# A change to a kernel

A Trainium2 kernel in Tile for eight cores. Each change is traced through the code before it is run; then its result is given, and at the end why.

## The inputs

From the reference program:

~~~python
kernel_name = 'mk_seq_postln_d2_jaxref_r4_633cd6'
~~~

The reference program's inputs, by name, type and shape, before any split over the cores:

~~~text
L0_attn_x: bfloat16 [4, 1024, 256]
L0_attn_A: bfloat16 [16]
L0_attn_W_b: bfloat16 [16, 256]
L0_attn_b_b: bfloat16 [16]
L0_attn_W_c: bfloat16 [256, 16]
L0_attn_b_c: bfloat16 [256]
L0_attn_D: bfloat16 [256]
L0_attn_W_t: bfloat16 [1, 256]
L0_attn_b_t: bfloat16 [1]
L0_attn_W_o: bfloat16 [256, 256]
L0_attn_b_o: bfloat16 [256]
L0_ffn_Wg: bfloat16 [256, 8]
L0_ffn_W1: bfloat16 [8, 256, 512]
L0_ffn_b1: bfloat16 [8, 512]
L0_ffn_W2: bfloat16 [8, 512, 256]
L0_ffn_b2: bfloat16 [8, 256]
L1_attn_ln_w: bfloat16 [256]
L1_attn_ln_b: bfloat16 [256]
L1_attn_W_qkv: bfloat16 [256, 768]
L1_attn_b_qkv: bfloat16 [768]
L1_attn_W_proj: bfloat16 [256, 256]
L1_attn_b_proj: bfloat16 [256]
L1_ffn_w_gate: bfloat16 [704, 256]
L1_ffn_w_up: bfloat16 [704, 256]
L1_ffn_w_down: bfloat16 [256, 704]
~~~

## The kernel

This version passes the check below.

~~~python
from concourse import mybir
import concourse.bass as bass
dt = mybir.dt
BF, F32, I32, FR, H16 = dt.bfloat16, dt.float32, dt.int32, dt.float32r, dt.float16
AF = mybir.ActivationFunctionType
ALU = mybir.AluOpType
AX = mybir.AxisListType
G8 = [list(range(8))]
ALLAX = ("core_a", "core_b", "hbm")
def input_shard_spec():
    return {
        "L0_attn_x": (("core_a", "core_b"), None, None),
        "L1_ffn_w_gate": (ALLAX, None),
        "L1_ffn_w_up": (ALLAX, None),
        "L1_ffn_w_down": (ALLAX, None),
    }
def kernel(tc, ins, outs):
    nc = tc.nc
    V, S, GP, PE, SY = nc.vector, nc.scalar, nc.gpsimd, nc.tensor, nc.sync
    out = outs[0]
    from contextlib import ExitStack
    with ExitStack() as es:
        cst = es.enter_context(tc.tile_pool(name="cst", bufs=1))
        rvp = es.enter_context(tc.tile_pool(name="rvp", bufs=2))
        sm = es.enter_context(tc.tile_pool(name="sm", bufs=4))
        psS = es.enter_context(tc.tile_pool(name="psS", bufs=2, space=bass.MemoryType.PSUM))
        psG = es.enter_context(tc.tile_pool(name="psG", bufs=3, space=bass.MemoryType.PSUM))
        psO = es.enter_context(tc.tile_pool(name="psO", bufs=1, space=bass.MemoryType.PSUM))
        dr = es.enter_context(tc.tile_pool(name="dr", bufs=1, space=bass.MemoryType.DRAM))
        cnt = [0]
        def ct(shape, dtype=BF, name=None):
            cnt[0] += 1
            return cst.tile(shape, dtype, name=name or f"c{cnt[0]}")
        def gps(shape, dtype=F32):
            return psG.tile(shape, dtype, name="g", tag="g")
        es1 = ExitStack()
        s1 = es1.enter_context(tc.tile_pool(name="s1", bufs=1))
        def st1(shape, dtype=BF, name=None):
            return s1.tile(shape, dtype, name=name)
        pidv = V.partition_id()
        half_off = (pidv % 2) * 512
        partner = (pidv // 2) * 2 + 1 - (pidv % 2)
        ENG = mybir.EngineType
        early = ExitStack()
        early.enter_context(tc.manual_schedule(engines={ENG.PE, ENG.Activation, ENG.DVE, ENG.Pool}))
        xb = st1([128, 8, 256], name="xb")
        xin = ins["L0_attn_x"][0].rearrange("(j p) d -> p j d", p=128)
        SY.dma_start(out=xb[:, 0:4], in_=xin[:, 0:4])
        SY.dma_start(out=xb[:, 4:8], in_=xin[:, 4:8])
        identf = ct([128, 128], F32, name="identf")
        GP.memset(identf[:], 0.0)
        GP.affine_select(out=identf[:], in_=identf[:], compare_op=ALU.not_equal, fill=1.0, base=0,
                         pattern=[[-1, 128]], channel_multiplier=1)
        pexp = ct([128, 3], F32, name="pexp")
        V.memset(pexp[:, 0:2], -0.5)
        V.memset(pexp[:, 2:3], 0.5)
        wbt = st1([64, 256], name="wbt")
        V.memset(wbt[:], 0.0)
        wcb = st1([128, 2, 33], name="wcb")
        V.memset(wcb[:], 0.0)
        e32 = ct([1, 33], name="e32")
        V.memset(e32[:], 0.0)
        V.memset(e32[:, 32:33], 1.0)
        wz = ct([128, 512], name="wz")
        V.memset(wz[:], 0.5)
        ident = ct([128, 128], name="ident")
        V.tensor_copy(ident[:], identf[:])
        mask = ct([128, 2], F32, name="mask")
        V.tensor_reduce(out=mask[:], in_=identf[:].rearrange("p (g a j) -> p a g j", a=2, j=16), op=ALU.add, axis=AX.XY)
        warm = ct([128, 1], F32, name="warm")
        S.activation(warm[:], pexp[:, 0:1], AF.Exp)
        S.dma_start(out=wbt[0:16, :], in_=ins["L0_attn_W_b"][:, :])
        S.dma_start(out=wbt[32:48, :], in_=ins["L0_attn_W_t"][:, :].to_broadcast([16, 256]))
        wo = st1([128, 2, 256], name="wo")
        wg = ct([128, 2, 8], name="wg")
        Dt = ct([128, 2], name="Dt")
        At = ct([16, 1], name="At")
        btt = ct([16, 1], name="btt")
        bbr = ct([1, 16], name="bbr")
        bor = ct([1, 256], name="bor")
        lnw = ct([128, 2], name="lnw")
        lnb = ct([128, 2], name="lnb")
        with nc.allow_non_contiguous_dma(reason="small vectors"):
            SY.dma_start(out=bbr[:], in_=ins["L0_attn_b_b"][:].rearrange("(o p) -> o p", o=1))
            SY.dma_start(out=At[:], in_=ins["L0_attn_A"][:].rearrange("(p o) -> p o", o=1))
            SY.dma_start(out=btt[:], in_=ins["L0_attn_b_t"][:].rearrange("(p o) -> p o", o=1).to_broadcast([16, 1]))
            SY.dma_start(out=wo[:], in_=ins["L0_attn_W_o"][:, :].rearrange("(k p) d -> p k d", p=128))
            SY.dma_start(out=Dt[:], in_=ins["L0_attn_D"][:].rearrange("(k p) -> p k", p=128))
            SY.dma_start(out=bor[:], in_=ins["L0_attn_b_o"][:].rearrange("(o p) -> o p", o=1))
            SY.dma_start(out=wcb[:, :, 0:16], in_=ins["L0_attn_W_c"][:, :].rearrange("(k p) n -> p k n", p=128))
            SY.dma_start(out=wcb[:, :, 32:33], in_=ins["L0_attn_b_c"][:].rearrange("(k p o) -> p k o", p=128, o=1))
            SY.dma_start(out=wg[:], in_=ins["L0_ffn_Wg"][:, :].rearrange("(k p) e -> p k e", p=128))
            b1n = ct([32, 128], name="b1n")
            SY.dma_start(out=b1n[:], in_=ins["L0_ffn_b1"][:, :].rearrange("e (t p) -> (e t) p", p=128))
            w1 = cst.tile([128, 8, 2, 512], BF, name="w1", tag="w1")
            w2 = ct([128, 8, 4, 256], name="w2")
            for e in range(8):
                SY.dma_start(out=w1[:, e], in_=ins["L0_ffn_W1"][e].rearrange("(k p) h -> p k h", p=128))
                SY.dma_start(out=w2[:, e], in_=ins["L0_ffn_W2"][e].rearrange("(k p) d -> p k d", p=128))
                if e == 1:
                    b2t = ct([8, 256], name="b2t")
                    SY.dma_start(out=b2t[:], in_=ins["L0_ffn_b2"][:, :])
            SY.dma_start(out=lnw[:], in_=ins["L1_attn_ln_w"][:].rearrange("(k p) -> p k", p=128))
            SY.dma_start(out=lnb[:], in_=ins["L1_attn_ln_b"][:].rearrange("(k p) -> p k", p=128))
        wqkv = ct([128, 2, 768], name="wqkv")
        SY.dma_start(out=wqkv[:], in_=ins["L1_attn_W_qkv"][:, :].rearrange("(k p) c -> p k c", p=128))
        bqn = ct([6, 128], name="bqn")
        SY.dma_start(out=bqn[:], in_=ins["L1_attn_b_qkv"][:].rearrange("(t p) -> t p", p=128))
        wpn = ct([128, 2, 256], name="wpn")
        wpj = ins["L1_attn_W_proj"]
        SY.dma_start(out=wpn[:], in_=wpj[:, :].rearrange("(k p) c -> p k c", p=128))
        bpr = ct([1, 256], name="bpr")
        SY.dma_start(out=bpr[:], in_=ins["L1_attn_b_proj"][:].rearrange("(o p) -> o p", o=1))
        fw = ct([128, 3, 176], name="fw")
        for i, nm in enumerate(("gate", "up", "down")):
            src = ins["L1_ffn_w_" + nm][:, :].flatten().rearrange("(p f) -> p f", p=128)
            SY.dma_start(out=fw[:, i, :], in_=src)
        ones = ct([1, 512], name="ones")
        GP.memset(ones[:], 1.0)
        ha = st1([33, 512], FR, name="ha")
        GP.memset(ha[:].bitcast(F32), 0.0)
        GP.memset(ha[32:33, :].bitcast(F32), 1.0)
        def keep_warm(n, cols=512):
            for _ in range(n):
                d = gps([128, 512])
                PE.matmul(d[:, 0:cols], wz[:, 0:128], wz[:, 0:cols], start=True, stop=True)
        xT = st1([128, 2, 1024], name="xT")
        wbT = st1([128, 2, 64], name="wbT")
        woT = st1([128, 2, 256], name="woT")
        asc = ct([16, 2], F32, name="asc")
        bth = ct([16, 1], F32, name="bth")
        th = st1([16, 1024], F32, name="th")
        dec = st1([16, 1024], F32, name="dec")
        hs = st1([16, 1024], F32, name="hs")
        xts = []
        for hf in range(2):
            pt = psS.tile([128, 2, 512], BF, name="S", tag="S")
            for k in range(2):
                for j in range(4):
                    PE.transpose(pt[:, k, j * 128:(j + 1) * 128], xb[:, hf * 4 + j, k * 128:(k + 1) * 128], ident[:])
            if hf == 0:
                V.tensor_copy(xT[:, :, 0:512], pt[:])
                pw = gps([128, 2, 64], BF)
                for k in range(2):
                    PE.transpose(pw[:, k, :], wbt[:, k * 128:(k + 1) * 128], ident[0:64, 0:64])
                V.tensor_copy(wbT[:], pw[:])
                V.tensor_scalar(bth[:], btt[:], 0.5, None, ALU.mult)
                V.tensor_scalar(asc[:, 0:1], At[:], 0.495, None, ALU.mult)
                V.tensor_scalar(asc[:, 1:2], At[:], 0.505, None, ALU.mult)
            else:
                S.copy(xT[:, :, 512:1024], pt[:])
        pbs = []
        for hf in range(2):
            hsl = slice(hf * 512, (hf + 1) * 512)
            pb = gps([64, 512])
            PE.matmul(pb[:], wbT[:, 0, :], xT[:, 0, hsl], start=True, stop=False)
            PE.matmul(pb[0:16, :], bbr[:], ones[:], start=False, stop=False)
            PE.matmul(pb[:], wbT[:, 1, :], xT[:, 1, hsl], start=False, stop=True)
            S.activation(th[:, hsl], pb[32:48, :], AF.Tanh, bias=bth[:], scale=0.5)
            S.activation(dec[:, hsl], th[:, hsl], AF.Exp, bias=asc[:, 1:2], scale=asc[:, 0:1])
            pbs.append(pb)
            if hf == 0:
                pt = psS.tile([128, 2, 256], BF, name="S", tag="S")
                for k in range(2):
                    for m in range(2):
                        PE.transpose(pt[:, k, m * 128:(m + 1) * 128], wo[:, m, k * 128:(k + 1) * 128], ident[:])
        xTo = st1([128, 2, 512], FR, name="xTo")
        V.tensor_copy(xTo[:], xT[:, :, bass.ds(half_off, 512)])
        V.tensor_copy(woT[:], pt[:])
        Df = ct([128, 2], F32, name="Df")
        V.tensor_copy(Df[:], Dt[:])
        woD = st1([128, 2, 256], FR, name="woD")
        for k in range(2):
            V.tensor_scalar(woD[:, k], woT[:, k], Df[:, k:k + 1], None, ALU.mult)
        for k in range(2):
            GP.tensor_tensor(woD[:, k, k * 128:(k + 1) * 128], woD[:, k, k * 128:(k + 1) * 128], identf[:], ALU.add)
        V.tensor_tensor_scan(hs[:, 0:512], dec[:, 0:512], pbs[0][0:16, :], 0.0, ALU.mult, ALU.add)
        V.tensor_tensor_scan(hs[:, 512:1024], dec[:, 512:1024], pbs[1][0:16, :], hs[:, 511:512], ALU.mult, ALU.add)
        r2p = psO.tile([33, 256], F32, name="O", tag="O")
        for k in range(2):
            PE.matmul(r2p[:], wcb[:, k, :], woT[:, k, :], start=(k == 0), stop=False)
        PE.matmul(r2p[:], e32[:], bor[:], start=False, stop=True)
        R2 = st1([33, 256], FR, name="R2")
        S.copy(R2[:], r2p[:])
        V.tensor_copy(ha[0:16, :], hs[:, bass.ds(half_off, 512)])
        def ln_stats(src, nm, double=False):
            st = sm.tile([128, 6], F32, name="st", tag="st")
            V.bn_stats(st[:], src)
            mv = sm.tile([128, 2], F32, name="mv", tag="mv")
            V.bn_aggr(mv[:], st[:])
            if not double:
                ve = sm.tile([128, 1], F32, name="ve", tag="ve")
                V.tensor_scalar(ve[:], mv[:, 1:2], 1e-5, None, ALU.add)
                rs = sm.tile([128, 1], F32, name="rs", tag="rs")
                GP.tensor_tensor(rs[:], ve[:], pexp[:, 0:1], ALU.pow)
                return mv, rs
            ve = sm.tile([128, 3], F32, name="ve3", tag="ve3")
            V.tensor_scalar(ve[:, 0:1], mv[:, 1:2], 1e-5, None, ALU.add)
            V.tensor_scalar(ve[:, 1:3], mv[:, 1:2].to_broadcast([128, 2]), 1.0 + 1e-5, 1e-10, ALU.mult, ALU.add)
            rs = sm.tile([128, 3], F32, name="rs3", tag="rs3")
            GP.tensor_tensor(rs[:], ve[:], pexp[:], ALU.pow)
            return mv, rs
        acc = ct([128, 4, 256], F32, name="acc")
        x1T = ct([128, 2, 512], name="x1T")
        yps = []
        for hf in range(2):
            yp = psS.tile([128, 2, 256], F32, name="S", tag="S")
            for tt in range(2):
                tsl = slice((hf * 2 + tt) * 128, (hf * 2 + tt + 1) * 128)
                for k in range(2):
                    PE.matmul(yp[:, tt, :], xTo[:, k, tsl], woD[:, k, :], start=(tt == 0 and k == 0), stop=False)
            yps.append(yp)
        b1T = ct([128, 32], F32, name="b1T")
        pt = gps([128, 32], BF)
        PE.transpose(pt[:], b1n[:], ident[0:32, 0:32])
        S.copy(b1T[:], pt[:])
        keep_warm(2)
        lnv = []
        for hf in range(2):
            yp = yps[hf]
            for tt in range(2):
                tsl = slice((hf * 2 + tt) * 128, (hf * 2 + tt + 1) * 128)
                PE.matmul(yp[:, tt, :], ha[:, tsl], R2[:], start=False, stop=(tt == 1))
            mv = sm.tile([128, 2, 2], F32, name="mv2", tag="mv2")
            ve = sm.tile([128, 2], F32, name="ve2", tag="ve2")
            for tt in range(2):
                st = sm.tile([128, 6], F32, name="st", tag="st")
                V.bn_stats(st[:], yp[:, tt, :])
                V.bn_aggr(mv[:, tt, :], st[:])
            V.tensor_scalar(ve[:], mv[:, :, 1], 1e-5, None, ALU.add)
            rs = sm.tile([128, 2], F32, name="rs2", tag="rs2")
            GP.tensor_tensor(rs[:], ve[:], pexp[:, 0:2], ALU.pow)
            lnv.append((mv, rs))
        def ln1(hf):
            mv, rs = lnv[hf]
            pt = gps([128, 2, 2, 128])
            for tt in range(2):
                t = hf * 2 + tt
                V.tensor_scalar(acc[:, t, :], yps[hf][:, tt, :], mv[:, tt, 0:1], rs[:, tt:tt + 1], ALU.subtract, ALU.mult)
                for k in range(2):
                    PE.transpose(pt[:, k, tt, :], acc[:, t, k * 128:(k + 1) * 128], identf[:])
            S.copy(x1T[:, :, hf * 256:(hf + 1) * 256].rearrange("p k (t c) -> p k t c", t=2), pt[:])
        keep_warm(5)
        ln1(0)
        ln1(1)
        es1.close()
        wk = es.enter_context(tc.tile_pool(name="wk", bufs=2, reuse_waits="tile"))
        scr = ct([128, 4, 8], F32, name="scr")
        sT = ct([8, 512], name="sT")
        def router(hf):
            lp = gps([128, 2, 8])
            for tt in range(2):
                tsl = slice((hf * 2 + tt) * 128, (hf * 2 + tt + 1) * 128)
                for k in range(2):
                    PE.matmul(lp[:, tt, :], x1T[:, k, tsl], wg[:, k, :], start=(k == 0), stop=(k == 1))
            yield
            lg = sm.tile([128, 2, 8], F32, name="lg", tag="lg")
            V.tensor_copy(lg[:], lp[:])
            t8 = sm.tile([128, 2, 8], F32, name="t8", tag="t8")
            for tt in range(2):
                V.max(t8[:, tt, :], lg[:, tt, :])
            nm = sm.tile([128, 2], F32, name="nm", tag="nm")
            V.tensor_scalar(nm[:], t8[:, :, 0], -1.0, None, ALU.mult)
            ee = sm.tile([128, 2, 8], F32, name="ee", tag="ee")
            for tt in range(2):
                S.activation(ee[:, tt, :], lg[:, tt, :], AF.Exp, bias=nm[:, tt:tt + 1])
            yield
            se = sm.tile([128, 2, 8], F32, name="se", tag="se")
            den = sm.tile([128, 2], F32, name="den", tag="den")
            for tt in range(2):
                V.scalar_tensor_tensor(se[:, tt, :], lg[:, tt, :], t8[:, tt, 1:2], ee[:, tt, :], ALU.is_ge, ALU.mult,
                                       accum_out=den[:, tt:tt + 1])
            rd = sm.tile([128, 2], F32, name="rd", tag="rd")
            V.reciprocal(rd[:], den[:])
            V.tensor_tensor(scr[:, 2 * hf:2 * hf + 2, :], se[:], rd[:].unsqueeze(2).to_broadcast([128, 2, 8]), ALU.mult)
            sb = sm.tile([128, 2, 8], BF, name="sb", tag="sb")
            V.tensor_copy(sb[:], scr[:, 2 * hf:2 * hf + 2, :])
            yield
            pt = gps([8, 2, 128], BF)
            for tt in range(2):
                PE.transpose(pt[:, tt, :], sb[:, tt, :], ident[:])
            V.tensor_copy(sT[:, hf * 256:(hf + 1) * 256], pt[:].rearrange("p a b -> p (a b)"))
            yield
            bp = gps([128, 2, 256])
            for tt in range(2):
                t = hf * 2 + tt
                PE.matmul(bp[:, tt, :], sT[:, t * 128:(t + 1) * 128], b2t[:], start=True, stop=True)
            V.tensor_tensor(acc[:, 2 * hf:2 * hf + 2, :], bp[:], acc[:, 2 * hf:2 * hf + 2, :], ALU.add)
        def moe(hf):
            csl = slice(hf * 256, (hf + 1) * 256)
            def h_half(e, i):
                if hf == 0 and i == 0:
                    hp = psS.tile([128, 2, 256], F32, name="S", tag="S")
                else:
                    hp = gps([128, 2, 256])
                hT = wk.tile([128, 2, 256], BF, name=f"hT{i}", tag=f"hT{i}", bufs=3)
                for a in range(2):
                    ht = 2 * i + a
                    for k in range(2):
                        PE.matmul(hp[:, a, :], w1[:, e, k, ht * 128:(ht + 1) * 128], x1T[:, k, csl], start=(k == 0), stop=(k == 1))
                for a in range(2):
                    ht = 2 * i + a
                    bias = b1T[:, e * 4 + ht:e * 4 + ht + 1]
                    if i == 0:
                        S.activation(hT[:, a, :], hp[:, a, :], AF.Relu, bias=bias)
                    else:
                        V.tensor_scalar(hT[:, a, :], hp[:, a, :], bias, 0.0, ALU.add, ALU.max)
                return hT
            def y(e, hTs):
                yp = gps([128, 2, 256])
                for tt in range(2):
                    for ht in range(4):
                        PE.matmul(yp[:, tt, :], hTs[ht // 2][:, ht % 2, tt * 128:(tt + 1) * 128], w2[:, e, ht, :],
                                  start=(ht == 0), stop=(ht == 3))
                for tt in range(2):
                    t = hf * 2 + tt
                    V.scalar_tensor_tensor(acc[:, t, :], yp[:, tt, :], scr[:, t, e:e + 1], acc[:, t, :], ALU.mult, ALU.add)
            prev = None
            for e in range(8):
                h0 = h_half(e, 0)
                yield
                h1 = h_half(e, 1)
                yield
                if prev is not None:
                    y(e - 1, prev)
                    yield
                prev = (h0, h1)
            y(7, prev)
            yield
        lnf = ct([128, 4], F32, name="lnf")
        wq = ct([128, 2, 768], H16, name="wq")
        bqT = ct([128, 6], F32, name="bqT")
        bvb = ct([128, 2], name="bvb")
        crow = ct([1, 256], name="crow")
        def attn_prep():
            V.tensor_copy(lnf[:, 0:2], lnw[:])
            V.tensor_copy(lnf[:, 2:4], lnb[:])
            GP.tensor_copy(wq[:], wqkv[:])
            pt = gps([128, 6], BF)
            PE.transpose(pt[:], bqn[:], ident[0:6, 0:6])
            V.tensor_copy(bqT[:], pt[:])
            V.tensor_copy(bvb[:], pt[:, 4:6])
            V.tensor_scalar(bqm[:], bqT[:, 0:2], 0.25, None, ALU.mult)
            GP.memset(QT[0][:].bitcast(F32), 0.0)
        def crow_prep():
            cp = gps([1, 256])
            for m in range(2):
                PE.matmul(cp[:], bvb[:, m:m + 1], wpn[:, m, :], start=(m == 0), stop=False)
            PE.matmul(cp[:], ones[:, 0:1], bpr[:], start=False, stop=True)
            V.tensor_copy(crow[:], cp[:])
        def quant_steps(src, dst, n, tg, eng, mul=V):
            nbuf = 1 if tg == "w" else 2
            nb = n // 16
            b3 = lambda ap: ap.rearrange("p (a b) -> p a b", b=16)
            am = wk.tile([128, nb], F32, name="am" + tg, tag="am" + tg, bufs=nbuf)
            V.tensor_reduce(out=am[:], in_=b3(src), op=ALU.max, axis=AX.X, apply_absolute_value=True)
            yield
            sc = wk.tile([128, nb], F32, name="sc" + tg, tag="sc" + tg, bufs=nbuf)
            V.tensor_scalar(sc[:], am[:], 1.0 / 6.0, 1e-12, ALU.mult, ALU.max)
            iv = wk.tile([128, nb], F32, name="iv" + tg, tag="iv" + tg, bufs=nbuf)
            V.reciprocal(iv[:], sc[:])
            yield
            xn = wk.tile([128, n], F32, name="xn" + tg, tag="xn" + tg, bufs=nbuf)
            V.tensor_tensor(b3(xn[:]), b3(src), iv[:].unsqueeze(2).to_broadcast([128, nb, 16]), ALU.mult)
            yield
            mg = wk.tile([128, n], F32, name="mg" + tg, tag="mg" + tg, bufs=nbuf)
            V.tensor_scalar(mg[:].bitcast(I32), xn[:].bitcast(I32), 0x7FFFFFFF, None, ALU.bitwise_and)
            V.tensor_scalar(mg[:], mg[:], 1.25, 4194304.0, ALU.max, ALU.mult)
            eng.tensor_tensor(xn[:], xn[:], mg[:], ALU.add)
            q = wk.tile([128, n], BF, name="q" + tg, tag="q" + tg, bufs=nbuf)
            eng.tensor_tensor(q[:], xn[:], mg[:], ALU.subtract)
            yield
            mul.tensor_tensor(b3(dst), b3(q[:]), sc[:].unsqueeze(2).to_broadcast([128, nb, 16]), ALU.mult)
        def quant(src, dst, n, tg, eng=GP, mul=V):
            for _ in quant_steps(src, dst, n, tg, eng, mul):
                pass
        wT = ct([128, 8, 544], name="wT")
        def ffn_prep():
            fq = ct([128, 528], name="fq")
            yield from quant_steps(fw[:].rearrange("p a b -> p (a b)"), fq[:], 528, "w", GP)
            dq = dr.tile([3, 88 * 256], BF, name="dq")
            SY.dma_start(out=dq[:].rearrange("a (p f) -> p a f", p=128), in_=fq[:].rearrange("p (a f) -> p a f", a=3))
            gu = ct([88, 2, 256], name="gu")
            SY.dma_start(out=gu[:], in_=dq[0:2, :].rearrange("a (p f) -> p a f", p=88))
            dn = ct([32, 704], name="dn")
            SY.dma_start(out=dn[:], in_=dq[2:3, :].rearrange("a (p f) -> (a p) f", p=32))
            ws = ct([128, 544], name="ws")
            GP.memset(ws[:, 512:544], 0.0)
            yield
            pt = gps([128, 2, 2, 88], BF)
            for a in range(2):
                for k in range(2):
                    PE.transpose(pt[:, a, k, :], gu[:, a, k * 128:(k + 1) * 128], ident[0:88, 0:88])
            V.tensor_copy(ws[:, 0:352].rearrange("p (a k j) -> p a k j", a=2, k=2), pt[:])
            yield
            pt = gps([128, 6, 32], BF)
            for k in range(6):
                w = 128 if k < 5 else 64
                PE.transpose(pt[0:w, k, :], dn[:, k * 128:k * 128 + w], ident[0:32, 0:32])
            V.tensor_copy(ws[:, 352:512].rearrange("p (k j) -> p k j", k=5), pt[:, 0:5, :])
            V.tensor_copy(ws[0:64, 512:544], pt[0:64, 5, :])
            with tc.collective(replica_groups=G8, shared_outs=[wT[:]], sems=1) as cc:
                (recv,) = cc.sems
                cc.remote_dma_broadcast_einops(wT[:], ws[:], remote_sem=recv, repeat="R p f -> S p R f")
                cc.wait_inc(recv, 16, acquire=[wT[:]])
        zn = ct([128, 4, 256], F32, name="zn")
        zc = ct([128, 4], F32, name="zc")
        KT = ct([128, 2, 1024], FR, name="KT")
        QT = [ct([128, 2, 8, 256], FR, name="QT"), None]
        qst = [None, None]
        Va = ct([128, 8, 16, 32], name="Va")
        GP.memset(Va[:], 0.0)
        GP.memset(Va[:, :, :, 16:17], 1.0)
        identr = ct([128, 128], FR, name="identr")
        GP.tensor_copy(identr[:], identf[:])
        znT = [ct([128, 2, 256], H16, name=f"znT{h}") for h in range(2)]
        evp = es.enter_context(tc.tile_pool(name="evp", bufs=1))
        ev = [None, None]
        oacc = ct([128, 4, 512], FR, name="oacc")
        def ln2(hf):
            mv = sm.tile([128, 2, 2], F32, name="mv2", tag="mv2")
            ve = sm.tile([128, 2, 3], F32, name="ve3", tag="ve3")
            rs = sm.tile([128, 2, 3], F32, name="rs3", tag="rs3")
            for tt in range(2):
                st = sm.tile([128, 6], F32, name="st", tag="st")
                V.bn_stats(st[:], acc[:, hf * 2 + tt, :])
                V.bn_aggr(mv[:, tt, :], st[:])
            V.tensor_scalar(ve[:, :, 1:3], mv[:, :, 1:2].to_broadcast([128, 2, 2]), 1.0 + 1e-5, 1e-10, ALU.mult, ALU.add)
            GP.tensor_tensor(rs[:, :, 1], ve[:, :, 1], pexp[:, 0:2], ALU.pow)
            V.tensor_scalar(ve[:, :, 0], mv[:, :, 1], 1e-5, None, ALU.add)
            yield
            pt = gps([128, 2, 256])
            for tt in range(2):
                t = hf * 2 + tt
                V.tensor_scalar(zn[:, t, :], acc[:, t, :], mv[:, tt, 0:1], rs[:, tt, 1:2], ALU.subtract, ALU.mult)
                for k in range(2):
                    PE.transpose(pt[:, k, tt * 128:(tt + 1) * 128], zn[:, t, k * 128:(k + 1) * 128], identf[:])
            for k in range(2):
                V.tensor_scalar(znT[hf][:, k, :], pt[:, k, :], lnf[:, k:k + 1], lnf[:, 2 + k:3 + k], ALU.mult, ALU.add)
            ev[hf] = evp.tile([128, 8, 512], H16, name="ev", tag="ev")
            with tc.collective(replica_groups=G8, shared_outs=[ev[hf][:]], sems=1) as cc:
                (recv,) = cc.sems
                cc.remote_dma_broadcast_einops(ev[hf][:], znT[hf][:].rearrange("p k t -> p (k t)"), remote_sem=recv,
                                               repeat="R p f -> S p R f")
                cc.wait_inc(recv, 16, acquire=[ev[hf][:]])
            GP.tensor_tensor(rs[:, :, 0:3:2], ve[:, :, 0:3:2], pexp[:, 0:3:2].unsqueeze(1).to_broadcast([128, 2, 2]), ALU.pow)
            GP.tensor_tensor(zc[:, 2 * hf:2 * hf + 2], rs[:, :, 0], rs[:, :, 2], ALU.mult)
            GP.tensor_scalar(zc[:, 2 * hf:2 * hf + 2], zc[:, 2 * hf:2 * hf + 2], 2.0, None, ALU.mult)
            yield
        bqm = ct([128, 2], F32, name="bqm")
        def kv(src, blk, act=False):
            kp = gps([128, 2, 256])
            for m in range(2):
                for k in range(2):
                    PE.matmul(kp[:, m, :], wq[:, k, 256 + m * 128:256 + (m + 1) * 128], src[:, k, :], start=(k == 0), stop=(k == 1))
            V.tensor_copy(KT[:, :, blk * 256:(blk + 1) * 256], kp[:])
            vp = gps([128, 2, 256])
            for tt in range(2):
                for k in range(2):
                    PE.matmul(vp[:, tt, :], src[:, k, tt * 128:(tt + 1) * 128], wq[:, k, 512:768], start=(k == 0), stop=(k == 1))
            vo = Va[:, 2 * blk:2 * blk + 2, :, 0:16]
            if act:
                S.copy(vo, vp[:].rearrange("p t (h d) -> p t h d", d=16))
            else:
                V.tensor_copy(vo, vp[:].rearrange("p t (h d) -> p t h d", d=16))
        def qprep():
            QT[1] = cst.tile([128, 2, 8, 256], FR, name="QTb", tag="w1")
            GP.memset(QT[1][:].bitcast(F32), 0.0)
        def qproj(hf, m, act=False):
            if m == 0:
                qst[hf] = cst.tile([128, 2, 256], FR, name="qst", tag="qst")
            qp = gps([128, 256])
            for k in range(2):
                PE.matmul(qp[:], wq[:, k, m * 128:(m + 1) * 128], znT[hf][:, k, :], start=(k == 0), stop=(k == 1))
            qo = qst[hf][:, m, :]
            if act:
                S.activation(qo, qp[:], AF.Identity, bias=bqm[:, m:m + 1], scale=0.25)
            else:
                V.tensor_scalar(qo, qp[:], bqT[:, m:m + 1], 0.25, ALU.add, ALU.mult)
            if m == 1:
                for h in range(8):
                    rows = slice(16 * h, 16 * h + 16)
                    SY.dma_start(out=QT[hf][rows, :, h, :].bitcast(F32), in_=qst[hf][rows, :, :].bitcast(F32))
        def job(ss, qo, qn, kts, first):
            nk = 256 // qn
            n = len(kts)
            return [dict(s=s_, ss=ss, qo=qo, qn=qn, kts=kts[g:g + nk], first=first, start=(g == 0), stop=(g + nk >= n))
                    for s_ in ss for g in range(0, n, nk)]
        def att_s(u):
            m, pr = u["s"] // 2, u["s"] % 2
            qo, qn = u["qo"], u["qn"]
            sp = psS.tile([128, 2, 512], F32, name="S", tag="S")
            nh = 512 // qn
            for b in range(2):
                j, h0 = (b, 4 * pr) if qn == 128 else (0, 4 * pr + 2 * b)
                kt = u["kts"][j]
                PE.matmul(sp[:, b, :], KT[:, m, kt * 128:(kt + 1) * 128], QT[qo // 256][:, m, h0:h0 + nh, qo % 256:qo % 256 + qn],
                          start=True, stop=True)
            P = wk.tile([128, 2, 512], BF, name="P", tag="P", bufs=6)
            S.activation(P[:], sp[:], AF.Exp, bias=-40.0)
            u["P"] = P
        curop = [None]
        def att_pv(u):
            s_, qn, qo = u["s"], u["qn"], u["qo"]
            ss = u["ss"]
            if u["start"] and s_ == ss[0]:
                curop[0] = psO.tile([128, len(ss), qn], F32, name="O", tag="O")
            op = curop[0][:, s_ - ss[0], :]
            for j, kt in enumerate(u["kts"]):
                for c in range(4):
                    b, o = (j, c * qn) if qn == 128 else (c // 2, (c % 2) * qn)
                    PE.matmul(op[32 * c:32 * c + 32], Va[:, kt, 4 * s_ + c, :], u["P"][:, b, o:o + qn],
                              start=(u["start"] and j == 0), stop=(u["stop"] and j == len(u["kts"]) - 1),
                              tile_position=(0, 32 * c))
            if u["stop"] and s_ == ss[-1]:
                ov = oacc[:, ss[0]:s_ + 1, qo:qo + qn]
                if u["first"]:
                    V.tensor_copy(ov, curop[0][:])
                else:
                    V.tensor_tensor(ov, curop[0][:], ov, ALU.add)
                return True
            return False
        pend = []
        hold = [0]
        def step(u):
            att_s(u)
            pend.append(u)
            hold[0] -= 1
            for _ in range(2):
                if len(pend) > 2 and hold[0] < 0 and att_pv(pend.pop(0)):
                    hold[0] = 2
        def units(hf, kts, first):
            return [u for ss in ((0, 1), (2, 3)) for u in job(ss, hf * 256, 256, kts, first)]
        def drain():
            while pend:
                att_pv(pend.pop(0))
        def run(g, n=10 ** 9):
            for _ in range(n):
                if next(g, "end") == "end":
                    return
        yout = ct([128, 4, 258], name="yout")
        GP.memset(yout[:, :, 256:258], 0.0)
        flg = ct([128, 4, 8], F32, name="flg")
        def tail(t, fast=False, check=True, last=False):
            lag = (2, 1, 8, 1, 2, 6, 4, 1) if last else (3, 2, 8, 2, 3, 6, 3, 2)
            po = gps([128, 16, 17])
            for s_ in range(4):
                PE.matmul(po[:, 4 * s_:4 * s_ + 4, :], oacc[:, s_, t * 128:(t + 1) * 128],
                          identr[:].rearrange("p (c d) -> p c d", d=32)[:, :, 0:17], start=(s_ == 0), stop=(s_ == 3))
            rl = sm.tile([128, 16], F32, name="rl", tag="rl")
            V.reciprocal(rl[:], po[:, :, 16])
            msa = wk.tile([128, 256], BF, name="msa", tag="msa")
            V.tensor_tensor(msa[:].rearrange("p (h d) -> p h d", d=16), po[:, :, 0:16],
                            rl[:].unsqueeze(2).to_broadcast([128, 16, 16]), ALU.mult)
            if check:
                lc = sm.tile([128, 16], F32, name="lc", tag="lc")
                V.tensor_scalar(lc[:], po[:, :, 16], 1e-30, 1e33, ALU.max, ALU.min)
                okc = sm.tile([128, 1], F32, name="okc", tag="okc")
                V.scalar_tensor_tensor(lc[:], lc[:], 1.0, po[:, :, 16], ALU.mult, ALU.is_equal, accum_out=okc[:])
                V.tensor_copy(yout[:, t, 256:257], okc[:])
            yield lag[0]
            pt = gps([128, 2, 128], BF)
            for k in range(2):
                PE.transpose(pt[:, k, :], msa[:, k * 128:(k + 1) * 128], ident[:])
            msT = wk.tile([128, 2, 128], BF, name="msT", tag="msT")
            V.tensor_copy(msT[:], pt[:])
            yield lag[1]
            pp = gps([128, 256])
            for m in range(2):
                PE.matmul(pp[:], msT[:, m, :], wpn[:, m, :], start=(m == 0), stop=False)
            PE.matmul(pp[:], ones[:, 0:128], crow[:], start=False, stop=True)
            y3 = wk.tile([128, 256], F32, name="y3", tag="y3")
            V.scalar_tensor_tensor(y3[:], zn[:, t, :], zc[:, t:t + 1], pp[:], ALU.mult, ALU.add)
            mv, rs = ln_stats(y3[:], "3")
            x3 = wk.tile([128, 256], F32, name="x3", tag="x3")
            V.tensor_scalar(x3[:], y3[:], mv[:, 0:1], rs[:], ALU.subtract, ALU.mult)
            xq = wk.tile([128, 256], BF, name="xq", tag="xq")
            quant(x3[:], xq[:], 256, "x", V if fast else GP, V if fast else GP)
            yield lag[2]
            pt = gps([128, 2, 128], BF)
            for k in range(2):
                PE.transpose(pt[:, k, :], xq[:, k * 128:(k + 1) * 128], ident[:])
            xqT = wk.tile([128, 2, 128], BF, name="xqT", tag="xqT")
            V.tensor_copy(xqT[:], pt[:])
            yield lag[3]
            hq = wk.tile([128, 704], BF, name="hq", tag="hq")
            hh = wk.tile([128, 704], F32, name="hh", tag="hh")
            steps = []
            for c in range(2):
                gp = gps([128, 352])
                for k in range(2):
                    PE.matmul(gp[:], xqT[:, k, :], wT[:, 4 * c:4 * c + 4, k * 88:(k + 1) * 88], start=(k == 0), stop=(k == 1))
                up = gps([128, 352])
                for k in range(2):
                    PE.matmul(up[:], xqT[:, k, :], wT[:, 4 * c:4 * c + 4, 176 + k * 88:176 + (k + 1) * 88], start=(k == 0), stop=(k == 1))
                tg = wk.tile([128, 352], F32, name="tg", tag="tg")
                S.activation(tg[:], gp[:], AF.Tanh, scale=0.5)
                V.scalar_tensor_tensor(tg[:], tg[:], 1.0, gp[:], ALU.add, ALU.mult)
                if fast and c == 1:
                    run(steps[0], 1)
                hc = hh[:, c * 352:(c + 1) * 352]
                V.scalar_tensor_tensor(hc, tg[:], 0.5, up[:], ALU.mult, ALU.mult)
                steps.append(quant_steps(hc, hq[:, c * 352:(c + 1) * 352], 352, "h", GP if c == 0 or not fast else V,
                                         V if fast else GP))
                run(steps[c], 3)
                if c == 0:
                    if not fast:
                        run(steps[0])
                    yield lag[4]
            if fast:
                run(steps[0])
                run(steps[1])
                yield 1
            else:
                run(steps[1], 1)
                yield lag[5]
                run(steps[1])
                yield lag[6]
            hqT = wk.tile([128, 6, 128], BF, name="hqT", tag="hqT")
            dp = None
            for lo, hi in (((0, 2), (2, 6)) if fast else ((0, 6),)):
                pt = gps([128, hi - lo, 128], BF)
                for k in range(lo, hi):
                    w = 128 if k < 5 else 64
                    PE.transpose(pt[0:w, k - lo, :], hq[:, k * 128:k * 128 + w], ident[:])
                S.copy(hqT[:, lo:min(hi, 5)], pt[:, 0:min(hi, 5) - lo])
                if hi == 6:
                    S.copy(hqT[0:64, 5], pt[0:64, 5 - lo])
                if not fast:
                    yield lag[7]
                if dp is None:
                    dp = gps([128, 256])
                for k in range(lo, hi):
                    w = 128 if k < 5 else 64
                    PE.matmul(dp[:], hqT[0:w, k, :], wT[0:w, :, 352 + k * 32:352 + (k + 1) * 32], start=(k == 0), stop=(k == 5))
            if last:
                yield 1
            y4 = wk.tile([128, 256], F32, name="y4", tag="y4")
            V.tensor_tensor(y4[:], dp[:], x3[:], ALU.add)
            mv, rs = ln_stats(y4[:], "4")
            (GP if last else V).tensor_scalar(yout[:, t, 0:256], y4[:], mv[:, 0:1], rs[:], ALU.subtract, ALU.mult)
            gather(t, check)
        rv2 = []
        orow = out[:].rearrange("b s d -> (b s) d").rearrange("(r t p) d -> t p r d", t=4, p=128)
        def gather(t, check):
            rv = rvp.tile([128, 8, 258], BF, name="rv", tag="rv")
            with tc.collective(replica_groups=G8, shared_outs=[rv[:]], sems=1) as cc:
                (recv,) = cc.sems
                cc.remote_dma_broadcast_einops(rv[:], yout[:, t, :], remote_sem=recv, repeat="R p f -> S p R f")
                cc.wait_inc(recv, 16, acquire=[rv[:]])
            SY.dma_start(out=orow[t], in_=rv[:, :, 0:256])
            if t == 2 and check:
                rv2.append(rv)
            elif check:
                V.tensor_copy(flg[:, t, :], rv[:, :, 256])
        def exact(t):
            for s_ in range(4):
                m, pr = s_ // 2, s_ % 2
                op = psO.tile([128, 128], F32, name="O", tag="O")
                for c in range(4):
                    sp = psS.tile([128, 2, 512], F32, name="S", tag="S")
                    for a in range(2):
                        PE.matmul(sp[:, a, :], QT[t // 2][:, m, 4 * pr + c, (t % 2) * 128:(t % 2 + 1) * 128], KT[:, m, a * 512:(a + 1) * 512],
                                  start=True, stop=True)
                    mx = sm.tile([128, 1], F32, name="mx", tag="mx")
                    V.tensor_reduce(out=mx[:], in_=sp[:].rearrange("p a b -> p (a b)"), op=ALU.max, axis=AX.X)
                    V.tensor_scalar(mx[:], mx[:], -1.0, None, ALU.mult)
                    P = wk.tile([128, 2, 512], BF, name="P", tag="P", bufs=6)
                    S.activation(P[:], sp[:], AF.Exp, bias=mx[:])
                    pt = gps([128, 8, 128], BF)
                    for kt in range(8):
                        PE.transpose(pt[:, kt, :], P[:, kt // 4, (kt % 4) * 128:(kt % 4 + 1) * 128], ident[:])
                    PT = wk.tile([128, 2, 512], BF, name="P", tag="P", bufs=6)
                    V.tensor_copy(PT[:].rearrange("p a b -> p (a b)"), pt[:].rearrange("p a b -> p (a b)"))
                    for kt in range(8):
                        PE.matmul(op[32 * c:32 * c + 32, :], Va[:, kt, 4 * s_ + c, :],
                                  PT[:, kt // 4, (kt % 4) * 128:(kt % 4 + 1) * 128], start=(kt == 0), stop=(kt == 7),
                                  tile_position=(0, 32 * c))
                V.tensor_copy(oacc[:, s_, t * 128:(t + 1) * 128], op[:])
        def partner_kv(hf, blk):
            zp = wk.tile([128, 2, 256], H16, name="zp", tag="zp", bufs=1)
            V.tensor_copy(zp[:].rearrange("p k t -> p (k t)"),
                          ev[hf][:, bass.ds(partner, 1), :].rearrange("p o f -> p (o f)"))
            kv(zp, blk)
        ra, rb = router(0), router(1)
        mA, mB = moe(0), moe(1)
        run(ra, 1)
        run(mA, 2)
        run(ra, 1)
        run(mA, 2)
        run(ra, 1)
        run(mA, 1)
        run(ra, 1)
        run(mA, 3)
        run(ra)
        run(mA, 2)
        run(rb, 1)
        run(mA, 1)
        run(rb, 1)
        run(mA, 3)
        run(rb, 1)
        run(mA, 2)
        attn_prep()
        run(mA, 1)
        run(rb, 1)
        run(mA, 3)
        run(rb)
        run(mA)
        la = ln2(0)
        run(la, 1)
        run(mB, 2)
        run(la)
        run(mB, 2)
        qproj(0, 0, True)
        kv(znT[0], 0, True)
        qproj(0, 1)
        run(mB, 5)
        u1 = units(0, [0, 1], True) + units(0, [2, 3], False)
        for n in range(4):
            step(u1[n])
            run(mB, 3)
        partner_kv(0, 1)
        run(mB)
        lb = ln2(1)
        run(lb, 1)
        for n in range(4, 16):
            step(u1[n])
            if n == 8:
                run(lb)
            if n == 11:
                kv(znT[1], 2)
                qprep()
            if n in (13, 14):
                qproj(1, n - 13)
        ffn = ffn_prep()
        crow_prep()
        jobs = [(t, kts, t > 1) for t, kts in ((0, [4, 5, 6, 7]), (1, [4, 5, 6, 7]), (2, list(range(8))), (3, list(range(8))))]
        uq = [u for t, kts, first in jobs for g in ([kts[:2], kts[2:]] if t == 0 else [kts])
              for u in job((0, 1, 2, 3), t * 128, 128, g, first)]
        live = []
        tails = {10: 0, 18: 1, 34: 2}
        heavy = False
        def unit(n):
            nonlocal heavy
            step(uq[n])
            heavy = False
            if n + 1 in tails:
                live.append([tail(tails[n + 1], last=(tails[n + 1] == 2)), 0])
            for lv in live:
                lv[1] -= 1
                if lv[1] <= 0:
                    lv[1] = next(lv[0], 10 ** 9)
                    heavy = True
        for n in range(8):
            unit(n)
            if n == 0:
                partner_kv(1, 3)
            if n in (1, 2, 3, 4, 6):
                run(ffn, 1)
        early.close()
        with tc.manual_schedule(engines={ENG.PE, ENG.Activation}):
            for n in range(8, 48):
                unit(n)
                if n in (14, 15):
                    run(ffn, 1)
            run(ffn)
            drain()
        with tc.manual_schedule(engines={ENG.PE, ENG.Activation, ENG.DVE, ENG.Pool}):
            t3 = tail(3, True)
            run(t3, 3)
            l2 = live[-1][0]
            for lv in live[:-1]:
                run(lv[0])
            run(l2, 3)
            run(t3, 1)
            run(l2)
            run(t3)
        V.tensor_copy(flg[:, 2, :], rv2[0][:, :, 256])
        fs = sm.tile([128, 1], F32, name="fs", tag="fs")
        V.tensor_reduce(out=fs[:], in_=flg[:].rearrange("p a b -> p (a b)"), op=ALU.add, axis=AX.X)
        onec = ct([128, 1], F32, name="onec")
        GP.memset(onec[:], 1.0)
        fp = gps([1, 1])
        PE.matmul(fp[:], fs[:], onec[:], start=True, stop=True)
        fi = ct([1, 1], I32, name="fi")
        V.tensor_scalar(fi[:], fp[:], -1.0, 65536.0, ALU.mult, ALU.add)
        bad = nc.values_load(fi[:], min_val=0, max_val=65536)
        with tc.If(bad > 0):
            for t in range(4):
                exact(t)
                run(tail(t, True, False))
~~~

## The check

Each version is built for the chip and then run in the instruction-level simulator with its race detector on. The run must end, and the outputs must be finite and agree with the reference within bounds. A version can fail by a data race, a semaphore race, a deadlock, NaN or inf, wrong values, a read of memory that it has not written, or a refusal by the build. The simulator fills memory that was never written with NaN and refuses most reads of bytes that still belong to an earlier tile. Tile gives a tile its slot at its first write; tiles of one tag take their slots in the order in which the code first writes them, while other ready work may be reordered; a deadlock over slots is found when the kernel is built.

## Change 1, to the kernel above

~~~diff
--- before.py
+++ after.py
@@ -738,7 +738,7 @@
         uq = [u for t, kts, first in jobs for g in ([kts[:2], kts[2:]] if t == 0 else [kts])
               for u in job((0, 1, 2, 3), t * 128, 128, g, first)]
         live = []
-        tails = {10: 0, 18: 1, 34: 2}
+        tails = {12: 0, 20: 1, 35: 2}
         heavy = False
         def unit(n):
             nonlocal heavy
~~~

### Trace

1. The diff has one hunk. `tails = {10: 0, 18: 1, 34: 2}` becomes `{12: 0, 20: 1, 35: 2}`. It moves the unit at which tails 0, 1 and 2 start by +2, +2 and +1. No shape or index changes. What moves is the emission position of tail work on every engine, which touches `oacc` reads, PSUM tag "g", and wk tags, among them msa, msT, y3, x3, xq, xqT, hh, hq, hqT and y4.

2. Size of the loop. For t=0, two groups of two key tiles give 4+4 units (0..7). For t=1, four key tiles give 2 units per s_, so 8 units (8..15). Tiles t=2 and t=3 give 4 units per s_, so 16 each (16..31 and 32..47). The total is 48, and the loops run n=0..7, then n=8..47.

3. Could a tail now read `oacc` before its last `att_pv`? All three starts move later while `step` is unchanged, so each tail sees at least as many completed `att_pv` calls as before. Every write of the tail's `oacc` columns that preceded the old start also precedes the new one. The later start cannot introduce a missing write here.

4. Tail timing by hand. A new entry has count 0, goes to -1 and runs at once. After that a returned lag L means the next run is at n+L. With `lag` (3,2,8,2,3,6,3,2), a middle tail has 8 yields and a final segment 29 units after its start.
   - Tail 0 starts at n=11, then 14, 16 (y3, x3), 24, 26, 29, 35, 38, and ends at 40 (`y4`, `gather`).
   - Tail 1 starts at n=19, then 22, 24 (x3), 32, 34, 37, 43, 46; the final segment falls due at 48.
   - Tail 2, with lag (2,1,8,1,2,...), starts at n=34, then 36, 37 (x3), 45, 46; the next is due at 48.

5. Does tail 1 end inside the loop? At n=46 its counter is set to 2, and at n=47 it falls to 1, which fails `if lv[1] <= 0`. There is no n=48. With the old start at n=17, the end came at 46. So tail 1 leaves the loop with its last segment unemitted: the `dp` matmuls, `V.tensor_tensor(y4[:], dp[:], x3[:], ALU.add)`, and the gather.

6. Slots of x3 inside the loop. `wk` has `bufs=2` and `x3` gives no override, so there are two slots. Tail 0 takes one at 16 and tail 1 the other at 24. Tail 2's x3 at n=37 must wait for tail 0's `y4` at n=40. Is that already a cycle? The block around n=8..47 is `manual_schedule(engines={ENG.PE, ENG.Activation})`, so DVE work may be reordered. The PE work that needs tail 2's x3 (the `xq` transposes) is at n=45, behind tail 0's `dp` matmuls at n=40. Tail 2's y3 can be written meanwhile, since tail 0's y3 is free. No cycle there.

7. Slots of x3 after the loop. The last block is `manual_schedule(engines={ENG.PE, ENG.Activation, ENG.DVE, ENG.Pool})`, so DVE follows code order. It begins with `run(t3, 3)`. The third piece of tail 3 runs `V.tensor_scalar(x3[:], y3[:], ...)`, the fourth first write of tag x3 in the main path. Tail 2 still holds one slot, since its `y4` comes only with the later `run(l2)`. Tail 1 holds the other, since its `y4` is emitted by `for lv in live[:-1]: run(lv[0])`, after `run(t3, 3)`.

8. Follow the wait. Tail 3's x3 write on DVE needs tail 1's x3 released. That release depends on tail 1's `y4`, a DVE instruction placed behind tail 3's x3 write in fixed order. Tail 2's release also lies behind it. Neither slot can be freed before the write that waits for it. With the old numbers, the loop over `live[:-1]` had nothing left to emit, so tail 1's slot was already free.

9. Remaining places. Tail 2 enters the last block with 5 yields done instead of 6; `run(l2, 3)` then goes through c=1, the rest of the quantization and hqT, and `run(l2)` finishes it, so no work is lost. The gathers are still emitted 0, 1, 2, 3, and `rv2[0]` is filled before its read.

10. Weighing. The only fault found is the circular wait on the two x3 slots, and it follows from code order on DVE whatever the timing. Data flow otherwise stays covered. The forecast is a deadlock over slots, expected to be found when the kernel is built.

Verdict before the run: it deadlocks (chance of passing: 4 in 100).

### Result

The version deadlocked.

~~~text
concourse.bass_interp.DeadlockException: Deadlock detected!
Tile g_2320 (needed by I-2321, InstMatmult from kernel.py::625) is waiting for a slot of tag 'g' (without tag= or offset=, a tile's tag is its name) of pool 'psG' (bufs=3); all of that tag's slots are held by g_2269, g_2294, g_2297.
Tile x3_2251 (needed by I-2252, InstTensorScalarPtr from kernel.py::576) is waiting for a slot of tag 'x3' (without tag= or offset=, a tile's tag is its name) of pool 'wk' (bufs=2); all of that tag's slots are held by x3_1642, x3_1972.
If the tiles on a line above must be live at the same time, raise bufs= for their tag or give some of them another tag.
Core 0, ins I-2255, InstTensorReduce from kernel.py::356 deadlocked waiting for instruction I-2252, InstTensorScalarPtr from kernel.py::576 to complete in instruction I-2255
Core 0, ins I-2257, InstTensorScalarPtr from kernel.py::359 deadlocked waiting for instruction I-2255, InstTensorReduce from kernel.py::356 to complete in instruction I-2257
Core 0, ins I-2259, InstReciprocal from kernel.py::361 deadlocked waiting for instruction I-2257, InstTensorScalarPtr from kernel.py::359 to complete in instruction I-2259
Core 0, ins I-2261, InstTensorTensor from kernel.py::364 deadlocked waiting for instruction I-2252, InstTensorScalarPtr from kernel.py::576 to complete in instruction I-2261
Core 0, ins I-2261, InstTensorTensor from kernel.py::364 deadlocked waiting for instruction I-2259, InstReciprocal from kernel.py::361 to complete in instruction I-2261
Core 0, ins I-2263, InstTensorScalarPtr from kernel.py::367 deadlocked waiting for instruction I-2261, InstTensorTensor from kernel.py::364 to complete in instruction I-2263
Core 0, ins I-2264, InstTensorScalarPtr from kernel.py::368 deadlocked waiting for instruction I-2263, InstTensorScalarPtr from kernel.py::367 to complete in instruction I-2264
[cut]
~~~

## Trying a fix

Steps 7 and 8 found this fault: `x3_2251`, needed at line 576, is tail 3's x3. Its two slots are held by `x3_1642` of tail 1 and `x3_1972` of tail 2, released only by later `y4` writes. `g_2320` at line 625, tail 2's `hqT` transposes, is likely a consequence. Emitting tail 1's remainder before `run(t3, 3)` frees one slot.

~~~diff
--- before.py
+++ after.py
@@ -768,8 +768,8 @@
         with tc.manual_schedule(engines={ENG.PE, ENG.Activation, ENG.DVE, ENG.Pool}):
             t3 = tail(3, True)
-            run(t3, 3)
             l2 = live[-1][0]
             for lv in live[:-1]:
                 run(lv[0])
+            run(t3, 3)
             run(l2, 3)
             run(t3, 1)
~~~

Tail 1's `y4` now precedes tail 3's x3 on DVE, so only tail 2 holds an x3 slot there. Tail 2 has five yields done; `run(l2, 3)` reaches its `hqT` and `run(l2)` finishes before tail 3 writes hh and hq. The `flg` copy of gather 1 now stands ahead of tail 3 in fixed order, but every core sends that gather first. A hidden slot fault in the shifted loop remains the smaller risk. Chance of passing: 88 in 100.

The patched version was refused by the build.

~~~text
(Matmult: I-1347)Source Kernel "test_kernel:timed_kernel"File "kernel.py",line 548 [INTERNAL_ERROR] [NCC_IXCG864] ISA check failed - Please open a support ticket at https:/issues/new. You may also be able to obtain more information using the 'XLA_IR_DEBUG' and 'XLA_HLO_DEBUG' environment variables.
~~~

### A second try, on top of the first

The run reports no deadlock: the first cause no longer shows, and a build refusal it hid appears. Counting lines from `x3` at 576 (`tails` then falls on 741), 548 is the `po` matmul in `tail`. I-1347 is likely tail 0's. The message names no rule. Of the printed float32r matmuls only this one has an odd innermost run: `[:, :, 0:17]` into `po` of `[128, 16, 17]`; the others end in 256, 512 or 128. The shifted `tails` line moves its place: after unit 7's `att_pv` at n=9, `hold` stops pops at 10 and 11, so it now follows `att_s`, not `att_pv`. That an odd float32r run is refused there is likely, not shown. A likely repair is an even run in both `po` and the identity slice, which also serves every tail.

~~~diff
--- before.py
+++ after.py
@@ -544,8 +544,8 @@
         def tail(t, fast=False, check=True, last=False):
             lag = (2, 1, 8, 1, 2, 6, 4, 1) if last else (3, 2, 8, 2, 3, 6, 3, 2)
-            po = gps([128, 16, 17])
+            po = gps([128, 16, 18])
             for s_ in range(4):
                 PE.matmul(po[:, 4 * s_:4 * s_ + 4, :], oacc[:, s_, t * 128:(t + 1) * 128],
-                          identr[:].rearrange("p (c d) -> p c d", d=32)[:, :, 0:17], start=(s_ == 0), stop=(s_ == 3))
+                          identr[:].rearrange("p (c d) -> p c d", d=32)[:, :, 0:18], start=(s_ == 0), stop=(s_ == 3))
             rl = sm.tile([128, 16], F32, name="rl", tag="rl")
             V.reciprocal(rl[:], po[:, :, 16])
~~~

Each matmul now writes 4 runs of 18, and `po` takes 16 x 18 x 4 = 1152 bytes, inside one 2 KiB bank. The added column selects row 32c+17 of `oacc`, which comes from the zeroed column 17 of `Va`; readers still use 0:16 and 16, so values stay. The base built with 17, so the refusal may rest on the new neighbour instead; that is the main risk. Chance of passing: 50 in 100.

The patched version passed the check.

The run confirms that no slot deadlock remains and that the build accepts 18 columns; the patched version was not run on a chip. It does not show why 17 built in the base, nor whether the new neighbour alone set off the refusal. The patch cures the slot cycle and keeps the shifted starts. It gives up the chance for tail 3's first three pieces to precede tail 1's rest.

## Why change 1 failed

A tag with `bufs=2` has two slots, and an `x3` is free only after its last reader, the `y4` add. Before the change tail 1 started at n=17 and finished at 46, so its slot was free when the last block began.

The second fault lies in the build for the chip. The runs bear out only that the float32r `po` matmul with runs of 17 was refused in the shifted place and accepted with 18.

On a chip. The build stops while the instructions are being ordered, so no program exists and nothing reaches a chip.

The trace in hindsight. Steps 5, 7 and 8 decided the first fault and hold. The yield counts were recounted: tail 1 is next due at 48, tail 2 leaves the loop with five yields against six before, and there are 48 units.

Step 10 took the slot wait for the only fault. The build refusal of the `po` matmul came to light only after the wait was gone. The trace had no ground to foresee it, since the kernel before the change was built with the same 17 columns. It also did not foresee the wait on tag `g`, which disappeared with the reordering.

To carry over. When start offsets of generator-driven stages move, recount whether each still finishes inside its loop. Then check, for every tag, whether a fixed-order engine meets a new tile's first write before the last reads that free the old slots. A deadlock can hide a later refusal by the build, so its cure does not yet show that the version builds.
